# A change to a kernel

A Trainium2 kernel in raw Bass. Each change is traced through the code before it is run; then its result is given, and at the end why.

## The inputs

From the reference program:

~~~python
kernel_name = 'mk_audio_tower_d2_tok_audfeat512_r4_ba1c73'
~~~

The reference program's inputs, by name, type and shape:

~~~text
x: float32 [32, 750, 64]
L0_tok_W: float32 [1024, 128]
L0_tok_b: float32 [128]
L0_tok_gamma: float32 [128]
L0_tok_beta: float32 [128]
L0_attn_A_log: float32 [128, 16]
L0_attn_ln_gamma: float32 [128]
L0_attn_ln_beta: float32 [128]
L0_attn_delta_W: float32 [128, 1]
L0_attn_delta_b: float32 [1]
L0_attn_B_W: float32 [128, 2048]
L0_attn_B_b: float32 [2048]
L0_attn_C_W: float32 [128, 2048]
L0_attn_C_b: float32 [2048]
L0_attn_D_W: float32 [128, 128]
L0_attn_D_b: float32 [128]
L0_attn_D_scale: float32 [128]
L0_attn_key_W: float32 [128, 64]
L0_attn_key_b: float32 [64]
L0_attn_recall_W: float32 [64, 128]
L0_attn_recall_b: float32 [128]
L0_attn_gate_W: float32 [128, 1]
L0_attn_gate_b: float32 [1]
L0_attn_M: float32 [64, 64]
L0_ffn_w_gating: float32 [128, 6]
L0_ffn_gamma: float32 [128]
L0_ffn_w1: float32 [6, 128, 512]
L0_ffn_w2: float32 [6, 512, 128]
L1_attn_qkv_w: float32 [384, 128]
L1_attn_qkv_b: float32 [384]
L1_attn_rpb: float32 [16, 13]
L1_attn_proj_w: float32 [128, 128]
L1_attn_proj_b: float32 [128]
L1_ffn_router_w: float32 [11, 128]
L1_ffn_W1: float32 [6, 128, 341]
L1_ffn_b1: float32 [6, 341]
L1_ffn_W2: float32 [6, 341, 128]
L1_ffn_b2: float32 [6, 128]
~~~

## The kernel

This version passes the check below. Parts that the changes do not touch are left out, as marked.

~~~python
import math
from contextlib import ExitStack
import concourse.bass as bass
from concourse import mybir
def audio_tower(nc, t, out):
    f32 = mybir.dt.float32
    f32r = mybir.dt.float32r
    ALU = mybir.AluOpType
    ACT = mybir.ActivationFunctionType
    AX = mybir.AxisListType.X
    B, L, D = out.shape
    CB = 4
    NCH = B // CB
    NP = NCH // 2
    CT = CB * L
    TOK = B * L
    G = L + 1
    NS = 16
    NE = 6
    HID = 512
    HT = HID // D
    FF = 341
    FT = 3
    FR = FF - 2 * D
    K = 7
    HEADS = 16
    OH = K * HEADS
# ... lines 28 to 45 left out
    with ctx:
        def sb(name, shape, dt=f32):
            return ctx.enter_context(nc.sbuf_tensor("s_" + name, shape, dt))
        def sem(name):
            return ctx.enter_context(nc.semaphore(name))
        xfm = sb("xfm", [128, TOK])
        xnfm = sb("xnfm", [128, TOK])
        H = sb("H", [L, B, D])
        cols = sb("cols", [128, NCOL])
        rows = sb("rows", [128, 4, D])
        ident = sb("ident", [128, 128])
        wprep = sb("wprep", [128, 6, 128])
        w_D = sb("w_D", [128, 128])
        w_mem = sb("w_mem", [128, 128])
        MR = sb("MR", [64, 128])
        keyb = sb("keyb", [64, 1])
        unused = sb("unused", [128, 2])
        mem_b = sb("mem_b", [128, 1])
        stat = sb("stat", [L, 2, CB, 6])
        mv = sb("mv", [L, 2, CB, 2])
        rstd = sb("rstd", [L, 2, CB])
# ... lines 67 to 73 stand in the diff
        A_half = sb("A_half", [128, NS])
        A_neg = sb("A_neg", [128, NS])
        A_c = sb("A_c", [128, NS])
        gate = sb("gate", [L, B])
        slot = sb("slot", [L, B], mybir.dt.uint32)
        R_COLS = 10 * TOK + 1
        R = sb("R", [128, R_COLS])
        psum = ctx.enter_context(nc.psum_tensor("psum", [128, 8, 512], f32))
        x_sorted = nc.dram_tensor("x_sorted", (NTILE * TS, D), f32, kind="Internal").ap()
# ... lines 83 to 86 left out
        def take(*shape, parts=128):
            n = 1
            for s in shape:
                n *= s
            view = R[0:parts, taken[0]:taken[0] + n]
            taken[0] += n
            assert taken[0] <= R_COLS
            if len(shape) > 1:
                ax = "abcd"[:len(shape)]
                view = view.rearrange("p (" + " ".join(ax) + ") -> p " + " ".join(ax),
                                      **{x: s for x, s in zip(ax, shape)})
            return view
        def bank(b, parts=128, n=CT):
            return psum[0:parts, b, 0:n]
        def bank_tm(b):
            return psum[0:L, b, 0:CB * D].rearrange("p (j d) -> p j d", j=CB)
# ... lines 103 to 111 left out
        def wait_apart(eng, s, value):
            eng.wait_ge(s, value)
            eng.sem_inc(apart, 1)
# ... lines 115 to 133 left out
        def fm(tile, c):
            return tile[:, bass.ds(c * CT, CT)]
        def seqs(tile, c):
            return tile[:, bass.ds(c * CB, CB), :]
        def col(name, k=0):
            return cols[:, at[name] + k:at[name] + k + 1]
        class Norm:
            def __init__(self, tag, n):
# ... lines 142 to 147 left out
                self.xT_free = sem(tag + "_xT_free")
        def norm_stats(dve, nm, step, src, u):
# ... lines 150 to 154 left out
            ins.then_inc(nm.var_ready, 1)
        def norm_pool(pool, nm, step, u, c, ready, two):
# ... lines 157 to 159 left out
            if two:
# ... lines 161 to 164 left out
                step.add(pool.tensor_tensor(pa[:, u, :], pa[:, u, :], mv[:, u, :, 1], ALU.mult))
                step.wait(True)
                step.add(pool.tensor_scalar(pa[:, u, :], pa[:, u, :], 1.0, EPS, ALU.mult, ALU.add))
                step.wait()
                wait_apart(pool, nm.xs1_ready, c + 1)
                last = pool.tensor_tensor(rstd2[:, u, :], pa[:, u, :], mhalf[:, :], ALU.pow)
            last.then_inc(ready, 1)
        def norm_apply(dve, nm, u, c, two=False):
            dve.wait_ge(nm.xT_ready, nm.n * (c + 1))
# ... lines 174 to 180 stand in the diff
            wait_apart(act, nm.xs_ready, c + 1)
# ... lines 182 to 191 stand in the diff
                if w:
                    pe.wait_ge(nm.xs1_ready, c + 3)
                else:
                    pe.wait_ge(nm.xs_ready, c + 1)
# ... lines 196 to 208 stand in the diff
                    ins = act.activation(fm(xnfm, c), bank(b), ACT.Identity, scale=scale, bias=bias)
                ins.then_inc(nm.xT_free, 1)
        fresh()
        w_emb = take(4, 2, D)
# ... lines 213 to 218 stand in the diff
        nA0 = sem("a_var0_ready"), sem("a_rstd0_ready")
        xg_ready = [sem("xg_ready0"), sem("xg_ready1")]
        y_mm = sem("y_mm")
        y_fm_ready = sem("y_fm_ready")
        yT_ready = sem("yT_ready")
        yT_free = sem("yT_free")
        fresh()
        bufB = take(2, TOK)
        bufC = take(2, TOK)
        th = take(2, TOK)
        ea = take(TOK)
# ... lines 230 to 237 stand in the diff
        part = sb("part", [128, 2, NH])
        mean = sb("mean", [128, 2])
        skip_b = sb("skip_b", [128, 1])
        delta_mm, delta_act, delta_read = sem("delta_mm"), sem("delta_act"), sem("delta_read")
        wBC_ready = [sem("wBC_ready0"), sem("wBC_ready1")]
        bc_mm = sem("bc_mm")
        bc_free = sem("bc_free")
        C_ready = sem("C_ready")
        th_ready, ea_ready, ra_ready = sem("th_ready"), sem("ea_ready"), sem("ra_ready")
# ... lines 247 to 252 left out
        Y = xnfm
        sig = take(2, CT)
        cF = take(2, CT)
        lgx = take(2, CT)
# ... lines 257 to 273 left out
        prio = sb("prio", [128, 16])
# ... lines 275 to 278 left out
        before = take(L, parts=L)
# ... lines 280 to 289 left out
        tile_e = sb("tile_e", [L, NTILE], mybir.dt.int32)
# ... lines 291 to 313 left out
        taken[0] = R_COLS - B * D
        OG = take(B, D, parts=L)
        assert d_end <= R_COLS - B * D
        fresh()
        w_qkv = take(3, D)
        w_proj = take(D)
        sel = take(K, OH)
        spread = take(K, D, parts=OH)
        rpb_w = take(OH, parts=K)
# ... lines 323 to 329 stand in the diff
        pv_t = take(2, CT)
        mx = take(2, CB, HEADS, parts=L)
        sm = take(2, CB, HEADS, parts=L)
        qb = take(1)
        nE = Norm("e", 1)
        wE_ready, qb_ready = sem("wE_ready"), sem("qb_ready")
        qkv_mm, qkv_ready = sem("qkv_mm"), sem("qkv_ready")
        prod_r, S_mm, S_ready = sem("at_prod"), sem("S_mm"), sem("S_ready")
        ST_ready, sub_done, exp_done, P_ready = sem("ST_ready"), sem("sub_done"), sem("exp_done"), sem("P_ready")
# ... lines 339 to 341 left out
        v1 = take(NE, FF)
# ... lines 343 to 348 left out
        fh = take(3, FT, CT)
        facc = take(CT)
        ftmp = take(2, CT)
        fo = take(2, CB, D, parts=L)
        srep = take(CB)
        z = take(8, 16, parts=CB)
        zs = take(8, parts=CB)
        euler = take(NPART, parts=CB)
        bias_added = sem("bias_added")
        wcT = take(CB, parts=NPART)
        ew = take(NE, CB)
        ewT = take(CB, parts=NE)
        bb = take(CB)
# ... lines 362 to 367 stand in the diff
        pv_add = sem("pv_add")
        facc_add = sem("facc_add")
        f_mm, f_free = sem("f_mm"), sem("f_free")
        fo_mm, fo_free = sem("fo_mm"), sem("fo_free")
        fT_ready, out_ready = sem("fT_ready"), sem("out_ready")
        out_done = [sem("out_done0"), sem("out_done1")]
        FFN = ([(1, e, j) for e in (0, 1, 2) for j in range(FT)]
               + [(2, e, j) for e in (0, 1) for j in range(FT)]
               + [(1, 3, j) for j in range(FT)] + [(2, 2, j) for j in range(FT)]
# ... lines 377 to 381 left out
        def _(sp):
# ... lines 383 to 386 left out
            sp.dma_start(ident[:, :], t["ident"]).then_inc(wload, 16)
# ... lines 388 to 395 left out
            with sp.Fori(1, NP) as i:
                for u in range(2):
                    sp.wait_ge(y_mm, i * 2 + u + 1)
                    sp.dma_start(xg[:, u], t["xg"][bass.ds(i * 2 + u, 1)].rearrange("a p j n -> (a p) j n"))\
                        .then_inc(xg_ready[u], 16)
            with sp.Fori(0, NS // 2) as i:
                for u in range(2):
                    sp.wait_ge(w_split, i * 2 + u + 1)
                    sp.dma_start(wBC[:, u], t["wBC"][bass.ds(i * 2 + u, 1)].rearrange("a p w d -> (a p) w d"))\
# ... lines 405 to 408 left out
            for dst, name in ((before, "before"), (thr, "thr"), (tile_no, "tile_no"), (rest, "rest")):
                sp.dma_start(dst, t[name]).then_inc(w12_ready, 16)
            sp.wait_ge(scat_done, 16 * B)
            with sp.Fori(0, NTILE // 2) as i:
                for u in range(2):
                    sp.wait_ge(xT_mm, i * 2 + u + 1)
                    sp.dma_start(xt[:, u], x_sorted[bass.ds((i * 2 + u) * TS, TS)]).then_inc(xt_ready[u], 16)
            sp.wait_ge(stage_done, 4 * 4)
            for dst, name in ((w_qkv, "w_qkv"), (w_proj, "w_proj"), (sel, "sel"), (spread, "spread"),
                              (rpb_w, "rpb_w"), (posc, "posc")):
                sp.dma_start(dst, t[name]).then_inc(wE_ready, 16)
            for dst, name in ((v1, "v1"), (v2, "v2"), (v2b, "v2b"), (b1b, "b1b"), (b2, "b2"), (pw, "pw"),
                              (pwb, "pwb")):
                sp.dma_start(dst, t[name]).then_inc(wF_ready, 16)
            with sp.Fori(0, NP) as i:
                for u in range(2):
                    sp.wait_ge(out_ready, i * 2 + u + 1)
                    sp.dma_start(out[bass.ds((i * 2 + u) * CB, CB)].rearrange("b l d -> l b d"), fo[:, u])\
# ... lines 427 to 430 left out
        def _(pool):
# ... lines 432 to 446 left out
            def split_x(i):
                for u in range(2):
                    c = i * 2 + u
                    wait_apart(pool, nA.xT_free, 2 + 2 * c + 2)
                    pool.tensor_tensor(fm(xn_lo, c), fm(xnfm, c), fm(xn_hi, c).bitcast(f32), ALU.subtract)\
# ... lines 452 to 467 left out
            def split_weights(i):
                for u in range(2):
# ... lines 470 to 472 left out
                    pool.tensor_copy(w_hi[:, u], wBC[:, u]).then_inc(w_hi_ready, 1)
                    pool.wait_ge(w_hi_ready, n + 1)
                    pool.tensor_tensor(w_lo[:, u], wBC[:, u], w_hi[:, u].bitcast(f32), ALU.subtract)\
# ... lines 476 to 487 left out
            for b in range(B):
                pool.indirect_dma_start(x_sorted, bass.IndirectOffsetOnAxis(ap=slot[:, b:b + 1], axis=0),
                                        XN[:, b, :], None).then_inc(scat_done, 16)
            with pool.Fori(0, NTILE // 2) as i:
                for u in range(2):
                    wait_apart(pool, ot_ready, i * 2 + u + 3)
                    pool.dma_start(y_sorted[bass.ds((i * 2 + u) * TS, TS)], ot[:, u]).then_inc(ot_stored[u], 16)
# ... lines 495 to 497 left out
            def gather(c):
                if c >= 2:
                    pool.wait_ge(og_ready[c % 2], 16 * CB * (c // 2))
                for b in range(c * CB, (c + 1) * CB):
                    pool.indirect_dma_start(OG[:, b, :], None, y_sorted,
                                            bass.IndirectOffsetOnAxis(ap=slot[:, b:b + 1], axis=0))\
# ... lines 504 to 507 left out
            def add_experts(f, lo, hi, first_wait=None):
                for layer, e, j in FFN[lo:hi]:
                    if (layer, j) == (2, FT - 1):
                        if e == 0 and first_wait is not None:
# ... lines 512 to 520 left out
            def pool_chunk(c, u, att=True, ffn=True, out=True, nxt=True, gathers=()):
                f = c - 1
                if ffn:
                    pool.wait_ge(rt_max, f + 1)
                    pool.tensor_tensor(z[:, 1, 0:NPART], euler, z[:, 0, 0:NPART], ALU.pow).then_inc(rt_exp, 1)
                if att:
                    wait_apart(pool, nE.xs_ready, c + 1)
                    h = seqs(H, c)
# ... lines 529 to 531 left out
                if ffn:
                    add_experts(f, 0, 17, c - 1 if out else None)
                if att and nxt:
                    rstd_e(c + 1, 1 - u)
                if att:
                    for o in range(1, K):
                        wait_apart(pool, pb_free, c * K + o + 1)
                        pool.tensor_tensor(pv[:, u], pv[:, u], pv_t[:, o % 2], ALU.add).then_inc(pv_add, 1)
                        if ffn:
                            add_experts(f, 16 + o, 17 + o)
                        if o < K - 1:
                            wait_apart(pool, pv_add, c * (K - 1) + o)
                    if ffn:
                        add_experts(f, 23, 27)
                    wait_apart(pool, nF.var_ready, c + 1)
# ... lines 547 to 552 stand in the diff
            gather(2)
            gather(3)
            pool_chunk(0, 0, ffn=False, out=False, gathers=(4, 5))
            before_1 = step.n
            pool_chunk(1, 1, out=False, gathers=(6, 7))
            for i in step.loop(NP - 2, 2 * (step.n - before_1)):
                for u in range(2):
                    pool_chunk(i * 2 + 2 + u, u)
            pool_chunk(NCH - 2, 0)
            pool_chunk(NCH - 1, 1, nxt=False)
            pool_chunk(NCH, 0, att=False)
            stage_end(pool, 5)
        @block.scalar
        def _(act):
# ... lines 567 to 569 left out
            act.sem_inc(nA.xT_free, 2)
            act.sem_inc(C_ready, 2)
            def load_table(func, k):
                act.activation(unused[:, k:k + 1], ident[:, 0:1], func)
            def bias_copy(i):
                for u in range(2):
                    act.wait_ge(y_mm, i * 2 + u + 3)
                    act.wait_ge(yT_ready, i * 2 + u + 1)
                    act.activation(y_fm[:, u], bank(u), ACT.Identity, bias=col("tok_b"), scale=1.0)\
                        .then_inc(y_fm_ready, 1)
            def norms_fm(i):
                for u in range(2):
                    norm_second(act, nA, u, i * 2 + u)
                for u in range(2):
                    norm_copies(act, nA, u, i * 2 + u, (4, 5), col("ln_gamma"), col("ln_beta"), hi=xn_hi)
# ... lines 585 to 593 left out
            act.activation(dl[:, 1:1 + TOK], dl[:, 1:1 + TOK], ACT.Ln, bias=1.0, scale=1.0).then_inc(delta_act, 1)
            stage_end(act, 1)
            act.sem_inc(bc_free, 2)
            def decays(i):
                for u in range(2):
                    n = i * 2 + u
                    wait_apart(act, th_free, n + 1)
                    act.activation(th[:, u], dl[:, 1:1 + TOK], ACT.Tanh, scale=A_half[:, bass.ds(n, 1)])\
                        .then_inc(th_ready, 1)
                    wait_apart(act, ea_free, n + 1)
                    act.activation(ea, dl[:, 1:1 + TOK], ACT.Exp, scale=A_neg[:, bass.ds(n, 1)])\
                        .then_inc(ea_ready, 1)
                    wait_apart(act, ra_free, n + 1)
                    act.activation(ra[:, u], dl[:, 0:TOK], ACT.Exp, scale=A_pos[:, bass.ds(n, 1)])\
                        .then_inc(ra_ready, 1)
            def half(tile, u, h):
                return tile[:, u, h * HB * CT:(h + 1) * HB * CT].rearrange("p (s n) -> p s n", s=HB)
            def silus(i):
                for u in range(2):
                    n = i * 2 + u
                    act.wait_ge(B_free, n + 1)
                    for h in range(NH):
                        wait_apart(act, bc_mm, n * 2 * NH + h + 1)
                        act.activation(half(bufB, u, h), psum[:, h * HB:(h + 1) * HB, 0:CT], ACT.Silu,
                                       bias=cols[:, bass.ds(n + at["B_b"], 1)], scale=1.0,
# ... lines 619 to 621 left out
                    for h in range(NH):
                        wait_apart(act, bc_mm, n * 2 * NH + NH + h + 1)
                        act.activation(half(bufC, u, h), psum[:, h * HB:(h + 1) * HB, 0:CT], ACT.Silu,
                                       bias=cols[:, bass.ds(n + at["C_b"], 1)], scale=1.0).then_inc(bc_free, 1)
# ... lines 626 to 632 left out
            act.sem_inc(nC.xT_free, 2)
            def gates(i):
                for u in range(2):
                    act.wait_ge(hm_mm, i * 2 + u + 1)
                    act.wait_ge(hm_free, i * 2 + u + 1)
                    act.activation(sig[:, u], bank(2 + u), ACT.Sigmoid, bias=col("gate_b"), scale=1.0)\
                        .then_inc(sig_ready, 1)
            def logits_in(i):
                for u in range(2):
                    norm_second(act, nC, u, i * 2 + u, XN)
                for u in range(2):
                    act.wait_ge(lg_mm, i * 2 + u + 1)
                    norm_copies(act, nC, u, i * 2 + u, (6, 7), dst=lgx)
# ... lines 646 to 658 left out
            def gelu(t, u):
                act.wait_ge(hT_mm, t + 1)
                act.wait_ge(h_mm, t + 3)
                act.activation(hid[:, u], psum[:, 2 + u, 0:HID], ACT.Gelu).then_inc(hid_ready, 1)
            def rows_out(t, u, stored=None):
                if stored is not None:
                    act.wait_ge(ot_stored[u], stored)
                act.wait_ge(o_mm, t + 3)
                act.activation(ot[:, u], psum[:, 6 + u, 0:D], ACT.Copy).then_inc(ot_ready, 1)
# ... lines 668 to 679 left out
            act.sem_inc(nE.xT_free, 2)
            act.mul(qb, col("qkv_b"), SCALE).then_inc(qb_ready, 1)
            act.wait_ge(qb_ready, 1)
            norm_copies(act, nE, 0, 0, (7, 7))
            act.sem_inc(nF.xT_free, 2)
            act.sem_inc(f_free, 2)
            def gelus(f, lo, hi):
                for layer, e, j in FFN[lo:hi]:
                    if layer == 1:
                        kk = D if j < 2 else FR
                        if j == 0:
                            act.wait_ge(fo_mm, f * NE + e + 1)
                        wait_apart(act, f_mm, (f * NE + e) * FT + j + 1)
                        act.activation(fh[0:kk, e % 3, j], bank(j % 2 if e % 2 == 0 else (j + 1) % 2, kk), ACT.Gelu,
                                       bias=col("b1", 2 * e + j) if j < 2 else b1b[:, e:e + 1], scale=1.0)\
                            .then_inc(f_free, 1)
            def act_chunk(c, u, att=True, ffn=True, nxt=True):
                f = c - 1
                if att:
                    for k, b in enumerate((6, 7, 3)):
                        act.wait_ge(qkv_mm, c * 3 + k + 1)
                        act.activation(qkv[:, u, k], bank(b), ACT.Identity,
                                       bias=qb if k == 0 else col("qkv_b", k),
# ... lines 703 to 711 stand in the diff
                    if ffn:
                        load_table(ACT.Gelu, 1)
                if ffn:
                    gelus(f, 9, 17)
                if att:
                    act.wait_ge(PT_ready, c + 1)
                    act.activation(P_fm[:, u], bank(3, OH), ACT.Copy).then_inc(P_fm_ready, 1)
                if ffn:
                    gelus(f, 17, NF)
# ... lines 721 to 729 stand in the diff
                    act_chunk(i * 2 + u, u)
            act_chunk(NCH - 2, 0)
            act_chunk(NCH - 1, 1, nxt=False)
            act_chunk(NCH, 0, att=False)
            stage_end(act, 5)
        @block.vector
        def _(dve):
            step = Tally(dve, dve_step)
            dve.wait_ge(wload, N_PREP)
# ... lines 739 to 748 left out
            step.add(dve.tensor_scalar(A_half[:, :], A_inj[:, :], 0.5, None, ALU.mult))
            step.add(dve.tensor_scalar(A_neg[:, :], A_inj[:, :], -1.0, None, ALU.mult))
            step.add(dve.reciprocal(A_c[:, :], A_inj[:, :]))
            step.wait()
            step.add(dve.tensor_scalar(A_c[:, :], A_c[:, :], 0.5, None, ALU.mult))
            dve.wait_ge(prep_mm, 1)
            dve.tensor_copy(MR[:, :], psum[0:64, 7, 0:D]).then_inc(prep_cp, 1)
            dve.wait_ge(prep_mm, 2)
            step.add(dve.tensor_copy(w_mem[:, :], psum[:, 7, 0:D]))
# ... lines 758 to 764 stand in the diff
                    for j in range(CB):
                        step.add(dve.bn_stats(stat[:, u, j, :], src[:, j, :]))
                    step.wait(True)
                    for j in range(CB):
                        ins = dve.bn_aggr(mv[:, u, j, :], stat[:, u, j, :])
                    ins.then_inc(nA0[0], 1)
                for u in range(2):
                    c = i * 2 + u
                    src = bank_tm(2 + u)
                    dve.wait_ge(nA0[1], c + 1)
                    for j in range(CB):
                        ins = dve.tensor_scalar(yn[:, u, j, :], src[:, j, :], mv[:, u, j, 0:1], rstd[:, u, j:j + 1],
                                                ALU.subtract, ALU.mult)
                    ins.then_inc(yT_free, 1)
                    dve.wait_ge(yT_free, 2 + c + 1)
                    step.add(dve.tensor_tensor(yn[:, u], yn[:, u], row(0), ALU.mult))
                    step.wait()
                    step.add(dve.tensor_tensor(seqs(H, c), yn[:, u], row(1), ALU.add))
                    step.wait(True)
                    norm_stats(dve, nA, step, seqs(H, c), u)
# ... lines 785 to 790 stand in the diff
                    dve.wait_ge(delta_mm, c + 1)
                    dve.tensor_scalar(dl[:, bass.ds(c * CT + 1, CT)], bank(6 + u), col("delta_b"), 0.0, ALU.add, ALU.min)\
                        .then_inc(delta_read, 1)
            dve.memset(dl[:, 0:1], 0.0)
# ... lines 795 to 802 stand in the diff
            stage_end(dve, 1)
            dve.sem_inc(th_free, 2)
            dve.sem_inc(ea_free, 1)
            dve.sem_inc(ra_free, 2)
            dve.sem_inc(B_free, 2)
            for i in step.loop(NS // 2, 2 * 5):
                for u in range(2):
                    n = i * 2 + u
                    dve.wait_ge(th_ready, n + 1)
# ... lines 812 to 817 left out
                for u in range(2):
# ... lines 819 to 824 left out
                    dve.scalar_tensor_tensor(bufB[:, u], bufB[:, u], mean[:, u:u + 1], th[:, u],
                                             ALU.subtract, ALU.mult).then_inc(th_free, 1)
# ... lines 827 to 830 left out
                    step.add(dve.scalar_tensor_tensor(bufC[:, u], bufB[:, u], A_c[:, bass.ds(n, 1)], bufC[:, u],
# ... lines 832 to 836 left out
            for h in range(NH):
                dve.wait_ge(skip_mm, h + 1)
                y3 = Y[:, h * HB * CT:(h + 1) * HB * CT].rearrange("p (s n) -> p s n", s=HB)
                dve.scalar_tensor_tensor(y3, psum[:, h * HB:(h + 1) * HB, 0:CT], skip_b[:, 0:1], y3, ALU.add, ALU.add)
# ... lines 841 to 844 left out
            def memory_read(i):
                for u in range(2):
# ... lines 847 to 849 left out
                    step.add(dve.scalar_tensor_tensor(cF[:, u], bank(u), mem_b[:, 0:1], sig[:, u], ALU.add, ALU.mult))
                    step.wait()
                    dve.sem_inc(hm_free, 1)
                    dve.tensor_tensor(cF[:, u], cF[:, u], fm(Y, c), ALU.add).then_inc(cF_ready, 1)
            def onto_stream(i):
                for u in range(2):
                    c = i * 2 + u
                    dve.wait_ge(cT_ready, c + 3)
                    step.add(dve.tensor_tensor(seqs(H, c), bank_tm(4 + u), seqs(H, c), ALU.add))
                    step.wait()
                    dve.sem_inc(cT_free, 1)
                    norm_stats(dve, nC, step, seqs(H, c), u)
# ... lines 862 to 865 left out
            def logits_tm(i):
                for u in range(2):
                    c = i * 2 + u
                    dve.wait_ge(lg_mm, c + 3)
                    dve.tensor_copy(lg[:, bass.ds(c * CB, CB), :],
                                    psum[0:L, 6 + u, LG0:LG0 + CB * NE].rearrange("p (j e) -> p j e", j=CB))\
# ... lines 872 to 890 left out
            dve.tensor_tensor(lg, lg, per_e(r1), ALU.subtract).then_inc(rt_a, 1)
# ... lines 892 to 901 left out
            tt(cand, ex, cand, ALU.subtract)
# ... lines 903 to 924 left out
            n_all = psum[0:L, 1, 0:NE]
# ... lines 926 to 931 left out
            tt(start, start, n_tiles, ALU.subtract)
            step.add(dve.scalar_tensor_tensor(base, start, float(TS), psum[0:L, 0, 0:NE], ALU.mult, ALU.add))
# ... lines 934 to 944 left out
            def tile_in(t, u):
                dve.wait_ge(h_mm, t + 1)
                dve.wait_ge(xT_mm, t + 3)
                dve.tensor_scalar(xeT[:, u], psum[:, u, 0:TS], col("ffn_gamma"), None, ALU.mult).then_inc(xeT_ready, 1)
            def hidden_copy(t, u):
                dve.wait_ge(o_mm, t + 1)
                dve.wait_ge(hT_mm, t + 3)
                dve.tensor_copy(hidT[:, u].rearrange("p j t -> p (j t)"), psum[:, 4 + u, 0:HID]).then_inc(hidT_ready, 1)
# ... lines 953 to 961 left out
            def first_experts(c, u):
                dve.wait_ge(og_ready[u], 8 * CB * (c - u) + 16 * CB)
                g = gate[:, bass.ds(c * CB, CB)].rearrange("p (j o) -> p j o", o=1).to_broadcast([L, CB, D])
                step.add(dve.tensor_tensor(seqs(OG, c), seqs(OG, c), g, ALU.mult))
                step.wait()
                step.add(dve.tensor_tensor(seqs(H, c), seqs(H, c), seqs(OG, c), ALU.add))
                step.wait(True)
                norm_stats(dve, nE, step, seqs(H, c), u)
# ... lines 970 to 990 left out
            def ts(o, a, x, y, p, q=None):
                if q is None:
# ... lines 993 to 1005 left out
            def weigh_experts(f, lo, hi):
                for layer, e, j in FFN[lo:hi]:
                    if (layer, j) == (2, FT - 1):
# ... lines 1009 to 1011 left out
                        dve.tensor_tensor(ftmp[:, e % 2].rearrange("p (j l) -> p j l", j=CB),
                                          bank((2, 4)[e % 2]).rearrange("p (j l) -> p j l", j=CB), w, ALU.mult)\
                            .then_inc(fo_free, 1)
            def store_chunk(g, u, turn):
                dve.wait_ge(fT_ready, g + 1)
                dve.wait_ge(out_done[u], 16 * (turn + 1))
                dve.tensor_tensor(fo[:, u], bank_tm(6), seqs(H, g), ALU.add).then_inc(out_ready, 1)
            def dve_chunk(c, u, turn, att=True, ffn=True, out=True, nxt=True):
                f = c - 1
                if ffn:
                    dve.wait_ge(lgt_mm, f + 1)
                    ts(zz[0], psum[0:CB, 5, 448:448 + NPART], 1.0 / L, None, ALU.mult)
                    red(s1[0], zz[0], ALU.max)
                    dve.tensor_scalar(zz[0], zz[0], s1[0], None, ALU.subtract).then_inc(rt_max, 1)
                if att:
                    dve.wait_ge(qkv_ready, c * 3 + 3)
                    q3, k3 = (qkv[:, u, k].rearrange("p (j l) -> p j l", j=CB) for k in (0, 1))
                    p4 = prod.rearrange("p o (j l) -> p o j l", j=CB)
                    for lo, w0 in ((0, 0), (E1, L - K)):
                        dve.tensor_tensor(
                            p4[:, :, :, lo:lo + E0],
                            q3[:, :, lo:lo + E0].rearrange("p (o j) l -> p o j l", o=1).to_broadcast([D, K, CB, E0]),
                            k3[:, :, w0:w0 + K].rearrange("p j (o l) -> p o j l", l=1).to_broadcast([D, K, CB, E0]),
                            ALU.mult)
# ... lines 1036 to 1041 stand in the diff
                    step.add(dve.reciprocal(s1[1], s1[1]))
                    step.wait()
                    ts(zz[1], zz[1], s1[1], None, ALU.mult)
                    first_largest(zz[1], s1[2], zz[2])
                    step.add(dve.scalar_tensor_tensor(zz[3], zz[2], -2.0, zz[1], ALU.mult, ALU.add))
                    step.wait()
                    first_largest(zz[3], s1[3], zz[4])
                    step.add(dve.tensor_tensor(zz[2], zz[2], zz[4], ALU.add))
                    tt(s1[4], s1[2], s1[3], ALU.add)
# ... lines 1051 to 1055 left out
                if att:
                    s4 = psum[0:L, 5, 0:CB * OH].rearrange("p (j o h) -> p j h o", j=CB, o=K)
# ... lines 1058 to 1061 left out
                    dve.tensor_tensor(p4, s4, per_head(mx[:, u]), ALU.subtract).then_inc(sub_done, 1)
                if ffn:
                    dve.wait_ge(wcT_mm, f + 1)
                    dve.tensor_copy(wcT, psum[0:NPART, 5, 460:460 + CB]).then_inc(wcT_ready, 1)
                if att:
# ... lines 1067 to 1072 left out
                if ffn:
                    dve.wait_ge(ew_mm, f + 1)
                    step.add(dve.tensor_copy(ewT, psum[0:NE, 5, 488:488 + CB]))
                    step.add(dve.tensor_copy(ew, psum[:, 5, 464:464 + NE * CB].rearrange("p (e b) -> p e b", e=NE)))
# ... lines 1077 to 1081 left out
                    dve.tensor_copy(bb, psum[:, 5, 492:492 + CB]).then_inc(ew_ready, 1)
                    dve.wait_ge(ew_ready, f + 1)
                    weigh_experts(f, 0, 17)
                if att and nxt:
                    first_experts(c + 1, 1 - u)
                if att:
                    for o in range(K):
# ... lines 1089 to 1092 left out
                        for dst, a, b in windowed(u, o, bank(6 + o % 2), 2, dst_t):
                            ins = dve.tensor_tensor(dst, a, b, ALU.mult)
                        ins.then_inc(pb_free, 1)
                        if ffn:
                            weigh_experts(f, 17 + o, 18 + o)
                    if ffn:
# ... lines 1099 to 1101 left out
                    step.add(dve.tensor_tensor(seqs(H, c), bank_tm(3), seqs(H, c), ALU.add))
                    step.wait(True)
                    norm_stats(dve, nF, step, seqs(H, c), u)
                    if nxt:
                        normed_e(c + 1, 1 - u)
                    dve.wait_ge(nF.rstd_ready, c + 1)
                    norm_apply(dve, nF, u, c)
                if ffn:
                    weigh_experts(f, 27 if att else 17, NF)
                if att:
                    dve.wait_ge(nF.xT_free, c + 3)
                    dve.tensor_reduce(srep, fm(xnfm, c).rearrange("p (b l) -> p b l", b=CB), AX, ALU.add)\
# ... lines 1114 to 1116 left out
            dve_chunk(0, 0, 0, ffn=False, out=False)
# ... lines 1118 to 1124 left out
            dve_chunk(NCH, 0, NP, att=False)
# ... lines 1126 to 1128 left out
        def _(pe):
# ... lines 1130 to 1133 left out
            def embed(i):
                for u in range(2):
# ... lines 1136 to 1139 left out
                    for n in range(8):
                        j, h = n // 2, n % 2
                        ins = pe.matmul(bank(u).rearrange("p (b l) -> p b l", b=CB), w_emb[:, j, h, :],
                                        x4[:, j, :, h:h + L], start=(n == 0), stop=(n == 7))
                    ins.then_inc(y_mm, 1)
            def to_tm(i):
                for u in range(2):
# ... lines 1147 to 1149 left out
                    for j in range(CB):
                        ins = pe.transpose(bank_tm(2 + u)[:, j, :], y_fm[:, u, j * L:(j + 1) * L], ident[:, :])
                    ins.then_inc(yT_ready, 1)
            def to_fm(nm, i, banks):
                for u in range(2):
                    norm_transposes(pe, nm, u, i * 2 + u, banks)
            def delta(i):
                for u in range(2):
                    c = i * 2 + u
                    pe.wait_ge(nA.xT_free, 2 + 2 * c + 2)
                    pe.wait_ge(delta_read, c + 1)
                    pe.matmul(bank(6 + u), wprep[:, 1, :], fm(xnfm, c), start=True, stop=True).then_inc(delta_mm, 1)
# ... lines 1162 to 1166 left out
            pe.matmul(psum[0:64, 7, 0:D], wprep[0:64, 4, 0:64], wprep[0:64, 5, :], start=True, stop=True)\
                .then_inc(prep_mm, 1)
            pe.wait_ge(prep_cp, 1)
            pe.matmul(psum[:, 7, 0:D], wprep[0:64, 3, :], MR[:, :], start=True, stop=True)
            pe.matmul(psum[:, 7, D:D + 1], MR[:, :], keyb[:, :], start=True, stop=True).then_inc(prep_mm, 1)
# ... lines 1172 to 1180 left out
            def states(i):
                for u in range(2):
                    n = i * 2 + u
                    pe.wait_ge(w_split, 2 + n + 1)
                    for k in range(2):
                        for h in range(NH):
                            pe.wait_ge(bc_free, n * 2 * NH + k * NH + h + 1)
                            for c in range(h * HB, (h + 1) * HB):
                                a, b = c * CT, (c + 1) * CT
                                pe.matmul(bank(c), w_hi[:, u, k, :], xn_lo[:, a:b], start=True, stop=False)
                                pe.matmul(bank(c), w_lo[:, u, k, :], xn_hi[:, a:b], start=False, stop=False)
                                ins = pe.matmul(bank(c), w_hi[:, u, k, :], xn_hi[:, a:b], start=False, stop=True)
# ... lines 1193 to 1196 left out
            for c in range(NCH):
                pe.matmul(bank(c), w_D[:, :], xfm[:, c * CT:(c + 1) * CT], start=True, stop=False)
            for u in range(2):
                pe.wait_ge(prod_ready, NS - 1 + u)
                for c in range(NCH):
                    ins = pe.matmul(bank(c), ident[:, :], bufC[:, u, c * CT:(c + 1) * CT], start=False, stop=(u == 1))
# ... lines 1203 to 1207 left out
            def read_memory(i):
                for u in range(2):
                    c = i * 2 + u
                    pe.wait_ge(hm_free, c + 1)
                    pe.matmul(bank(u), w_mem[:, :], fm(Y, c), start=True, stop=True)
                    pe.matmul(bank(2 + u), wprep[:, 2, :], fm(Y, c), start=True, stop=True).then_inc(hm_mm, 1)
            def memory_tm(i):
                for u in range(2):
# ... lines 1216 to 1218 left out
                    for j in range(CB):
                        ins = pe.transpose(bank_tm(4 + u)[:, j, :], cF[:, u, j * L:(j + 1) * L], ident[:, :])
                    ins.then_inc(cT_ready, 1)
            def logits(i):
                for u in range(2):
                    c = i * 2 + u
                    pe.wait_ge(nC.xT_free, 2 + c + 1)
                    pe.wait_ge(lg_free, c + 1)
                    for j in range(CB):
                        ins = pe.matmul(psum[0:L, 6 + u, LG0 + j * NE:LG0 + (j + 1) * NE],
# ... lines 1229 to 1246 left out
            pe.matmul(psum[0:L, 0, 0:NE], before, row_n, start=True, stop=True)
            pe.matmul(psum[0:L, 1, 0:NE], ones, row_n, start=True, stop=True).then_inc(cnt_mm, 1)
            def tile_in(t, u):
                pe.wait_ge(xt_ready[u], 8 * (t - u) + 16)
                pe.transpose(psum[:, u, 0:TS], xt[:, u], ident[:, :]).then_inc(xT_mm, 1)
            e_new = [pe.alloc_register("e_new0"), pe.alloc_register("e_new1")]
            e_old = [pe.alloc_register("e_old0"), pe.alloc_register("e_old1")]
            def next_expert(t, u, keep=True):
                if keep:
                    pe.reg_mov(e_old[u], e_new[u])
                pe.reg_load(e_new[u], tile_e[0:1, bass.ds(t, 1)])
            def expert(reg):
                return pe.snap(reg, min_val=0, max_val=NE - 1)
            def layer1(t, u, e):
                pe.wait_ge(xeT_ready, t + 1)
                pe.wait_ge(hid_ready, t + 1)
                pe.matmul(psum[:, 2 + u, 0:HID], xeT[:, u], w1[:, bass.ds(e, 1), :].rearrange("p a h -> p (a h)"),
                          start=True, stop=True).then_inc(h_mm, 1)
            def turn(t, u):
                pe.wait_ge(hid_ready, t + 3)
                for j in range(HT):
                    ins = pe.transpose(psum[:, 4 + u, j * TS:(j + 1) * TS], hid[:, u, j * D:(j + 1) * D], ident[:, :])
                ins.then_inc(hT_mm, 1)
            def layer2(t, u, e):
                pe.wait_ge(hidT_ready, t + 1)
                pe.wait_ge(ot_ready, t + 1)
                for j in range(HT):
                    ins = pe.matmul(psum[:, 6 + u, 0:D], hidT[:, u, j], w2[:, bass.ds(e, 1), j].rearrange("p a d -> p (a d)"),
# ... lines 1275 to 1301 left out
            layer2(NTILE - 2, 0, expert(e_new[0]))
            layer2(NTILE - 1, 1, expert(e_new[1]))
            stage_end(pe, 4)
            pe.sem_inc(nE.xT_ready, 2)
            norm_transposes(pe, nE, 0, 0, (7, 7))
            pe.wait_ge(wE_ready, 6 * 16)
            pe.sem_inc(nF.xT_ready, 2)
            pe.sem_inc(fo_mm, 3)
            def ffn(f, lo, hi):
# ... lines 1311 to 1319 stand in the diff
                            pe.wait_ge(f_free, 2 + (f * NE + e) * FT + FT)
                        w = v2[:, e, j, :] if j < 2 else v2b[:, e, :]
                        ins = pe.matmul(bank((2, 4)[e % 2]), w, fh[0:kk, e % 3, j], start=(j == 0), stop=(j == FT - 1))
                        if j == FT - 1:
                            ins.then_inc(fo_mm, 1)
            def result_tm(g):
                pe.wait_ge(facc_add, g * NE + NE + 2)
                for j in range(CB):
                    ins = pe.transpose(bank_tm(6)[:, j, :], facc[:, j * L:(j + 1) * L], ident[:, :])
                ins.then_inc(fT_ready, 1)
            def pe_chunk(c, u, att=True, ffn_=True, out=True, nxt=True):
                f = c - 1
                if att:
                    pe.wait_ge(nE.xT_free, c + 3)
                    for k, b in enumerate((6, 7, 3)):
                        pe.matmul(bank(b), w_qkv[:, k, :], fm(xfm, c), start=True, stop=True).then_inc(qkv_mm, 1)
                if ffn_:
                    pe.wait_ge(srep_ready, f + 1)
                    pe.matmul(psum[0:CB, 5, 448:448 + NPART], srep, smallw[:, NE:NE + NPART], start=True, stop=True)\
                        .then_inc(lgt_mm, 1)
                    ffn(f, 0, 2)
                for o in range(K):
                    if att:
                        pe.wait_ge(prod_r, c * K + o + 1)
                        pe.matmul(bank(3, OH), sel[:, o, :], prod[:, o], start=(o == 0), stop=False)
                    if ffn_:
                        ffn(f, 2 + o, 3 + o)
                if att:
                    pe.matmul(bank(3, OH), rpb_w, posc, start=False, stop=True).then_inc(S_mm, 1)
                if out:
                    result_tm(c - 2)
                if ffn_:
                    wait_apart(pe, wc_ready, f + 1)
                    pe.transpose(psum[0:NPART, 5, 460:460 + CB], z[:, 5, 0:NPART], ident[0:CB, 0:CB]).then_inc(wcT_mm, 1)
                    ffn(f, 9, 11)
# ... lines 1355 to 1361 stand in the diff
                    ffn(f, 11, 14)
                    pe.wait_ge(wcT_ready, f + 1)
                    for e in range(NE):
                        pe.matmul(psum[:, 5, 464 + e * CB:464 + (e + 1) * CB], pwb[:, e, :], wcT, start=True, stop=True)
                    pe.matmul(psum[0:NE, 5, 488:488 + CB], pw, wcT, start=True, stop=True).then_inc(ew_mm, 1)
                    ffn(f, 14, 16)
                    pe.wait_ge(ewT_ready, f + 1)
                    pe.matmul(psum[:, 5, 492:492 + CB], b2, ewT, start=True, stop=True).then_inc(bb_mm, 1)
                    ffn(f, 16, 17)
                if att:
                    pe.wait_ge(P_ready, c + 1)
                    for j in range(CB):
                        ins = pe.transpose(psum[0:OH, 3, j * L:(j + 1) * L], P_tm[:, u, j], ident[0:L, 0:L])
                    ins.then_inc(PT_ready, 1)
                if ffn_:
                    ffn(f, 17, 19)
                if att:
                    pe.wait_ge(P_fm_ready, c + 1)
                    for o in range(K):
# ... lines 1381 to 1384 left out
                        pe.matmul(bank(6 + o % 2), spread[:, o, :], P_fm[:, u], start=True, stop=True).then_inc(pb_mm, 1)
                        if ffn_:
                            ffn(f, 19 + o, 20 + o)
                    if ffn_:
                        ffn(f, 26, 28)
# ... lines 1390 to 1393 left out
                    ins.then_inc(proj_mm, 1)
                    if ffn_:
                        ffn(f, 28, 32)
                    if nxt:
                        norm_transposes(pe, nE, 1 - u, c + 1, (7, 7))
                    if ffn_:
                        ffn(f, 32, NF)
                    norm_transposes(pe, nF, u, c, (5, 5))
                elif ffn_:
# ... lines 1403 to 1408 stand in the diff
                    pe_chunk(i * 2 + u, u)
            pe_chunk(NCH - 2, 0)
            pe_chunk(NCH - 1, 1, nxt=False)
            pe_chunk(NCH, 0, att=False)
            pe.wait_ge(out_ready, NCH - 1)
            result_tm(NCH - 1)
            stage_end(pe, 5)
def kernel(**inp):
    import numpy as np
# ... lines 1418 to 1420 left out
    B, S, C = a["x"].shape
    L = (S - 16) // 8 + 1
    G, D, CB, NS, NE, K, HEADS = L + 1, 128, 4, 16, 6, 7, 16
# ... lines 1424 to 1442 left out
    t["ident"] = np.eye(128, dtype=f)
# ... lines 1444 to 1451 left out
    TOK = B * L
# ... lines 1453 to 1478 left out
    t["v1"] = c_(v.transpose(1, 0, 2))
# ... lines 1480 to 1483 left out
    parts = [(6,), (5, 1), (4, 2), (4, 1, 1), (3, 3), (3, 2, 1), (3, 1, 1, 1), (2, 2, 2), (2, 2, 1, 1),
             (2, 1, 1, 1, 1), (1, 1, 1, 1, 1, 1)]
# ... lines 1486 to 1498 left out
~~~

## The check

Each version is built for the chip and then run in the instruction-level simulator with its race detector on. The run must end, and the outputs must be finite and agree with the reference within bounds. A version can fail by a data race, a semaphore race, a deadlock, NaN or inf, wrong values, a read of memory that it has not written, or a refusal by the build. The simulator fills memory that was never written with NaN and refuses most reads of bytes that still belong to an earlier tile.

## Change 1, to the kernel above

~~~diff
--- before.py
+++ after.py
@@ -67,7 +67,7 @@
         rstd2 = sb("rstd2", [L, 2, CB])
         pa = sb("pa", [L, 2, CB])
         mhalf = sb("mhalf", [L, CB])
-        xs = sb("xs", [L, 2, 2, CB, D])
+        xs = sb("xs", [L, 2, CB, D])
         smallw = sb("smallw", [128, 32])
         A_pos = sb("A_pos", [128, NS])
         A_inj = sb("A_inj", [128, NS])
@@ -174,7 +174,7 @@
             if two:
                 dve.wait_ge(nm.xs1_ready, c + 1)
             for j in range(CB):
-                ins = dve.tensor_scalar(xs[:, u, 0, j, :], H[:, bass.ds(c * CB + j, 1), :].rearrange("p a d -> p (a d)"),
+                ins = dve.tensor_scalar(xs[:, u, j, :], H[:, bass.ds(c * CB + j, 1), :].rearrange("p a d -> p (a d)"),
                                         mv[:, u, j, 0:1], rstd[:, u, j:j + 1], ALU.subtract, ALU.mult)
             ins.then_inc(nm.xs_ready, 1)
         def norm_second(act, nm, u, c, keep=None):
@@ -182,10 +182,10 @@
             if keep is None:
                 wait_apart(act, nm.xT_ready, nm.n * (c + 1))
             for j in range(CB):
-                dst = xs[:, u, 1, j, :]
+                dst = xs1[:, u, j, :]
                 if keep is not None:
                     dst = keep[:, bass.ds(c * CB + j, 1), :].rearrange("p a d -> p (a d)")
-                ins = act.activation(dst, xs[:, u, 0, j, :], ACT.Identity, scale=rstd2[:, u, j:j + 1], bias=0.0)
+                ins = act.activation(dst, xs[:, u, j, :], ACT.Identity, scale=rstd2[:, u, j:j + 1], bias=0.0)
             ins.then_inc(nm.xs1_ready, 1)
         def norm_transposes(pe, nm, u, c, banks):
             for w in range(nm.n):
@@ -196,13 +196,15 @@
                 pe.wait_ge(nm.xT_free, nm.n * c + w + 1)
                 b = banks[w if nm.n == 2 else u]
                 for j in range(CB):
-                    ins = pe.transpose(psum[:, b, j * L:(j + 1) * L], xs[:, u, w, j, :], ident[0:L, 0:L])
+                    ins = pe.transpose(psum[:, b, j * L:(j + 1) * L], (xs1 if w else xs)[:, u, j, :], ident[0:L, 0:L])
                 ins.then_inc(nm.xT_ready, 1)
         def norm_copies(act, nm, u, c, banks, scale=None, bias=None, dst=xfm, hi=None):
             for w in range(nm.n):
                 wait_apart(act, nm.xT_ready, 2 * nm.n + nm.n * c + w + 1)
                 b = banks[w if nm.n == 2 else u]
                 if w == 0:
+                    if nm.n == 1 and hi is not None:
+                        act.activation(fm(hi, c), bank(b), ACT.Copy)
                     ins = act.activation(dst[:, u] if dst is lgx else fm(dst, c), bank(b), ACT.Copy)
                 else:
                     act.activation(fm(hi, c), bank(b), ACT.Identity, scale=scale, bias=bias)
@@ -213,6 +215,7 @@
         xg = take(2, 4, CB * G)
         y_fm = take(2, CT)
         yn = take(2, CB, D, parts=L)
+        xs1 = take(2, CB, D, parts=L)
         zeros = take(NTILE * D)
         zeros_ready, fill_done = sem("zeros_ready"), sem("fill_done")
         nA = Norm("a", 2)
@@ -230,8 +233,10 @@
         ra = take(2, TOK)
         dl = take(1 + TOK)
         wBC = sb("wBC", [128, 2, 2, D])
-        w_hi = sb("w_hi", [128, 2, 2, D], f32r)
-        w_lo = sb("w_lo", [128, 2, 2, D], f32r)
+        split_hi = sb("split_hi", [128, NE * FF], f32r)
+        split_lo = sb("split_lo", [128, NE * FF], f32r)
+        w_hi, w_lo = (x[:, 0:4 * D].rearrange("p (u k d) -> p u k d", u=2, k=2) for x in (split_hi, split_lo))
+        v1_hi, v1_lo = (x[:, :].rearrange("p (e f) -> p e f", e=NE) for x in (split_hi, split_lo))
         xn_hi = sb("xn_hi", [128, TOK], f32r)
         xn_lo = sb("xn_lo", [128, TOK], f32r)
         w_hi_ready, w_split, x_split = sem("w_hi_ready"), sem("w_split"), sem("x_split")
@@ -323,7 +328,7 @@
         posc = take(CT, parts=K)
         qkv = take(2, 3, CT)
         prod = take(K, CT)
-        S_fm = take(2, CT, parts=OH)
+        S_fm = take(CT, parts=OH)
         P_tm = take(2, CB, OH, parts=L)
         P_fm = take(2, CT, parts=OH)
         pv = take(2, CT)
@@ -362,6 +367,7 @@
         assert taken[0] <= R_COLS - B * D
         nF = Norm("f", 1)
         wF_ready = sem("wF_ready")
+        v1_hi_ready, v1_split, xf_split = sem("v1_hi_ready"), sem("v1_split"), sem("xf_split")
         srep_ready, lgt_mm, rt_max, rt_exp = sem("srep_ready"), sem("lgt_mm"), sem("rt_max"), sem("rt_exp")
         wc_ready, wcT_mm, wcT_ready = sem("wc_ready"), sem("wcT_mm"), sem("wcT_ready")
         ew_mm, ewT_ready, bb_mm, ew_ready = sem("ew_mm"), sem("ewT_ready"), sem("bb_mm"), sem("ew_ready")
@@ -547,6 +553,10 @@
                     norm_pool(pool, nF, step, u, c, nF.rstd_ready, False)
                 if ffn:
                     add_experts(f, 27 if att else 17, NF)
+                if att:
+                    wait_apart(pool, nF.xT_free, c + 3)
+                    pool.tensor_tensor(fm(xn_lo, c), fm(xnfm, c), fm(xn_hi, c).bitcast(f32), ALU.subtract)\
+                        .then_inc(xf_split, 1)
             gather(0)
             gather(1)
             rstd_e(0, 0)
@@ -703,9 +713,12 @@
                                        scale=SCALE if k == 0 else 1.0).then_inc(qkv_ready, 1)
                 if ffn:
                     gelus(f, 0, 9)
+                else:
+                    act.wait_ge(wF_ready, 7 * 16)
+                    act.activation(v1_hi[:, :, :], v1, ACT.Copy).then_inc(v1_hi_ready, 1)
                 if att:
                     act.wait_ge(S_mm, c + 1)
-                    act.activation(S_fm[:, u], bank(3, OH), ACT.Copy).then_inc(S_ready, 1)
+                    act.activation(S_fm, bank(3, OH), ACT.Copy).then_inc(S_ready, 1)
                     load_table(ACT.Exp, 0)
                     act.wait_ge(sub_done, c + 1)
                     act.activation(P_tm[:, u], P_tm[:, u], ACT.Exp).then_inc(exp_done, 1)
@@ -721,9 +734,8 @@
                 if att and nxt:
                     norm_copies(act, nE, 1 - u, c + 1, (7, 7))
                 if att:
-                    norm_copies(act, nF, u, c, (5, 5), dst=xnfm)
+                    norm_copies(act, nF, u, c, (5, 5), dst=xnfm, hi=xn_hi)
             act_chunk(0, 0, ffn=False)
-            act.wait_ge(wF_ready, 7 * 16)
             act_chunk(1, 1)
             with act.Fori(1, NP - 1) as i:
                 for u in range(2):
@@ -758,7 +770,7 @@
             dve.tensor_tensor(mem_b[:, :], psum[:, 7, D:D + 1], col("recall_b"), ALU.add).then_inc(prep_read, 1)
             def row(k):
                 return rows[0:L, k:k + 1, :].to_broadcast([L, CB, D])
-            def stage_a(i):
+            def stage_a(i, delta_of=None):
                 for u in range(2):
                     dve.wait_ge(yT_ready, i * 2 + u + 3)
                     src = bank_tm(2 + u)
@@ -785,6 +797,8 @@
                 for u in range(2):
                     dve.wait_ge(nA.rstd_ready, i * 2 + u + 1)
                     norm_apply(dve, nA, u, i * 2 + u, True)
+                    if u == 0 and delta_of is not None:
+                        delta_arg(delta_of)
             def delta_arg(i):
                 for u in range(2):
                     c = i * 2 + u
@@ -795,8 +809,7 @@
             before_0 = step.n
             stage_a(0)
             for i in step.loop(NP - 1, step.n - before_0):
-                stage_a(i + 1)
-                delta_arg(i)
+                stage_a(i + 1, i)
             delta_arg(NP - 1)
             dve.wait_ge(delta_act, 2)
             step.add(dve.tensor_scalar(dl[:, 1:1 + TOK], dl[:, 1:1 + TOK], 0.5, None, ALU.min))
@@ -1036,6 +1049,9 @@
                     for o in range(K):
                         dve.tensor_tensor(p4[:, o, :, E0:E1], q3[:, :, E0:E1], k3[:, :, o:o + E1 - E0], ALU.mult)\
                             .then_inc(prod_r, 1)
+                if not ffn:
+                    dve.wait_ge(v1_hi_ready, 1)
+                    dve.tensor_tensor(v1_lo[:, :, :], v1, v1_hi[:, :, :].bitcast(f32), ALU.subtract).then_inc(v1_split, 1)
                 if ffn:
                     dve.wait_ge(rt_exp, f + 1)
                     red(s1[1], zz[1], ALU.add)
@@ -1311,9 +1327,14 @@
                 for layer, e, j in FFN[lo:hi]:
                     kk = D if j < 2 else FR
                     if layer == 1:
+                        if (e, j) == (0, 0):
+                            pe.wait_ge(xf_split, f + 1)
                         pe.wait_ge(f_free, (f * NE + e) * FT + j + 1)
-                        pe.matmul(bank(j % 2 if e % 2 == 0 else (j + 1) % 2, kk), v1[:, e, j * D:j * D + kk],
-                                  fm(xnfm, f), start=True, stop=True).then_inc(f_mm, 1)
+                        o = bank(j % 2 if e % 2 == 0 else (j + 1) % 2, kk)
+                        w_hi_, w_lo_ = v1_hi[:, e, j * D:j * D + kk], v1_lo[:, e, j * D:j * D + kk]
+                        pe.matmul(o, w_hi_, fm(xn_lo, f), start=True, stop=False)
+                        pe.matmul(o, w_lo_, fm(xn_hi, f), start=False, stop=False)
+                        pe.matmul(o, w_hi_, fm(xn_hi, f), start=False, stop=True).then_inc(f_mm, 1)
                     else:
                         if j == 0:
                             pe.wait_ge(fo_free, f * NE + e + 1)
@@ -1355,7 +1376,7 @@
                 if att:
                     pe.wait_ge(S_ready, c + 1)
                     for j in range(CB):
-                        ins = pe.transpose(psum[0:L, 5, j * OH:(j + 1) * OH], S_fm[:, u, j * L:(j + 1) * L],
+                        ins = pe.transpose(psum[0:L, 5, j * OH:(j + 1) * OH], S_fm[:, j * L:(j + 1) * L],
                                            ident[0:OH, 0:OH])
                     ins.then_inc(ST_ready, 1)
                 if ffn_:
@@ -1403,6 +1424,7 @@
                     ffn(f, 19, NF)
             pe_chunk(0, 0, ffn_=False, out=False)
             pe.wait_ge(wF_ready, 7 * 16)
+            pe.wait_ge(v1_split, 1)
             pe_chunk(1, 1, out=False)
             with pe.Fori(1, NP - 1) as i:
                 for u in range(2):
~~~

### Trace

**Step 1. The diff, hunk by hunk.**
- `xs` drops its pass axis, to [L, 2, CB, D]. `norm_apply` writes `xs[:, u, j, :]`.
- `norm_second` writes `xs1[:, u, j, :]` or `keep`, and reads `xs`.
- `norm_transposes` reads `xs1` when w is 1. `norm_copies` gains an extra copy into `hi` for n == 1.
- `xs1 = take(2, CB, D, parts=L)` sits in R before `zeros`.
- `w_hi`/`w_lo` become views of `split_hi`/`split_lo`, shared with `v1_hi`/`v1_lo`.
- `S_fm` loses its u axis. New semaphores: `v1_hi_ready`, `v1_split`, `xf_split`.
- Pool forms `xn_lo` at each chunk's end, ScalarE forms `v1_hi` in chunk 0, and the `wF_ready` wait moves there. VectorE forms `v1_lo`.
- `delta_arg` moves between the two `norm_apply` calls of `stage_a`.
- PE layer 1 becomes three f32r matmuls, with waits on `xf_split` and `v1_split`.

**Step 2. Does `xs1` have a writer for every reader?**
Only w == 1 reads it, so n must be 2. nA is `Norm("a", 2)`. nE and nF have n = 1. For nC, `norm_copies(... (6, 7), dst=lgx)` and the wait `nC.xT_free, 2 + c + 1` fit n = 1, and its `norm_second` uses `keep=XN`. So `xs1` is used in stage A alone. PE waits `xs1_ready, c + 3`; the c + 1 wait in `norm_apply` for slot reuse implies a start of 2, so c + 3 means chunk c was written. Reuse: ScalarE waits `xT_ready, nm.n * (c + 1)`. With start 2n, chunk 2 of nA waits for 6 = 4 + 2, so chunk 0 was transposed. That closes it.

**Step 3. Room and aliasing in R.**
With L = 63 and B = 32 (eight banks hold NCH chunks), TOK is 2016 and R_COLS 20161. Stage A takes 1024 + 2048 + 504 + 1024 + 1024 columns, then `zeros` starts at 5624. With NTILE near 22 it ends at about 8440, within R. `dl`, which is written during stage A, starts at 18144, so there is no overlap.
Does the shifted `zeros` meet a new neighbour? It formerly ended near 7416, inside `bufC` (4032 to 8064); now its tail reaches `th`, which ScalarE writes first in `decays`. The fill DMA reads `zeros`, and its `fill_done` wait is in lines left out. If that wait precedes `stage_end(…, 1)`, both regions are covered. This remains a small open risk.

**Step 4. SBUF growth.**
`xs` gives back 1024 words and the split pair grows from 1024 to 4092, net 2044 words or 8176 bytes per partition. The visible tensors come to roughly 40,500 words, about 158 KiB, below the 208 KiB usable. A full total cannot be formed.

**Step 5. Can the split buffers collide?**
`w_hi` and `w_lo` occupy columns 0 to 511 in stage 2. Their last readers are the `states` matmuls. The `v1` writes are in stage 5, after the stage ends. Views such as `w_hi[:, u, k, :]` keep their shapes, and 6 × 341 = 2046 fills `v1_hi` exactly.

**Step 6. Chunk 0 split of v1.**
ScalarE: `act.wait_ge(wF_ready, 7 * 16)`, all seven loads, then the Copy into `v1_hi`, inc 1. VectorE: `dve.wait_ge(v1_hi_ready, 1)`, then the subtraction. It reads `v1` ordered through ScalarE's wait. Both inputs start at partition 0, so the quadrant hazard is absent. Only chunk 0 has `ffn=False`, so each fires once. PE waits `v1_split, 1` before chunk 1.
Is there a cycle? ScalarE does this after the qkv copies, and VectorE after issuing `prod`, which PE needs for `S_mm`. Neither waits on something behind itself. The removed later wait on `wF_ready` is covered by the earlier one on the same queue, so `b1b` is loaded before `gelus`.

**Step 7. nF and the activations' split.**
`norm_copies` issues Copy into `fm(xn_hi, c)`, then Copy into `fm(xnfm, c)` with the `xT_free` inc. The Trainium skill's PSUM page says ScalarE's queue is strict FIFO, so the inc covers both. For nA, n == 2 skips the new branch.
Counts: ScalarE adds 2, then 1 per chunk. Pool waits c + 3: chunk 0 needs 3, chunk 4 needs 7, chunk 7 needs 10, each met only after that chunk's copy. Pool increments `xf_split` to 1, 5, 8. PE at f = 0, 4, 7 waits 1, 5, 8. Only pool increments it. GpSimd operands are all SBUF, each core on its own partitions, and xn_hi arrives through the ScalarE wait.

**Step 8. Does pool's late wait close a cycle?**
In chunk c pool runs `norm_pool`, then `add_experts(f, 27, NF)`, then waits `xT_free`. That needs PE's nF transposes, which need `norm_apply`, which needs `nF.rstd_ready`, given earlier by pool. The expert adds need VectorE's `weigh_experts(f, 27, NF)`, behind `norm_apply`, and PE's `ffn(f, 32, NF)`, before the nF transposes. PE's chunk c + 1 blocks at `xf_split` only after all of that was issued. No cycle. Chunk 8 has no att and needs only value 8, already given.

**Step 9. The three matmuls.**
They go to one bank with start on the first and stop on the last; nothing is issued between them. `f_free` still guards reuse. Widths are 128 or 85, the moving width is 252. The skill's PSUM page mentions float32r matmuls forcing col_grp, with clearing by written quadrants, so a partial M is not ruled out. Operands are f32r on both sides. The dropped lo × lo term is negligible.

**Step 10. Single `S_fm`.**
ScalarE rewrites it in chunk c + 1 after `S_mm, c + 2`. That matmul follows chunk c's transposes on PE, and the TensorE page states matmuls complete in program order. ScalarE also waited `PT_ready, c + 1`, which on PE is later than those transposes too. Closed.

**Step 11. Bank 5 and the moved `delta_arg`.**
Bank 5 is next written by `lgt_mm` after `srep_ready`, which VectorE sets after `nF.xT_free`, behind both reads.
In a stage A trip VectorE now runs `norm_apply` u = 0 of pair i + 1, `delta_arg(i)`, `norm_apply` u = 1. `delta_arg(i)` waits `delta_mm` up to 2i + 2. `delta(i)` needs nA copies of pair i and `delta_read`, none from pair i + 1. If PE issued both transposes of `to_fm` for pair i + 1 before `delta(i)`, the u = 1 transposes would wait on `xs_ready` behind `delta_arg(i)`: a deadlock. If `delta(i)` comes first, all is free. The PE loop's order is in lines 1172 to 1180, left out. `delta_arg` uses no Tally steps, so `step.n` stays the same.

**Step 12. Weighing.**
No printed line shows a failure. The open points are PE's hidden stage A order (deadlock) and the hidden `fill_done` wait (race), the former ranking first. The riskiest new access is PE's read of `xn_lo` and `xn_hi`, closed by `pe.wait_ge(xf_split, f + 1)`. The forecast is a pass.

Verdict before the run: it passes the check (chance of passing: 75 in 100).

### Result

The version passed the check.

## Why change 1 passed

A near version failed with a data race:

~~~text
RaceCondition: Single-core race (core 0)
WRITE(s_xn_hi) without proper synchronization with prior op WRITE(s_xn_hi) which is Activation instruction #14, but this WRITE is only synchronized with Activation instructions through #9.
Prior Instruction I-1417 : ACT Activation out=[dt.float32r@s_xn_hi_set:R[Activation_tmp_1415][[2944, 128], [1, 368]]] in=[dt.float32@psum_set+2048:[[4096, 128], [1, 368]], 0, 1, 0] func=ActivationFunctionType.Copy 
[cut]
~~~

From that version to this one:

~~~diff
--- before.py
+++ after.py
@@ -204,5 +204,5 @@
                 b = banks[w if nm.n == 2 else u]
                 if w == 0:
-                    if hi is not None:
+                    if nm.n == 1 and hi is not None:
                         act.activation(fm(hi, c), bank(b), ACT.Copy)
                     ins = act.activation(dst[:, u] if dst is lgx else fm(dst, c), bank(b), ACT.Copy)
~~~

The easiest place to break was `norm_copies`, which now has two places that write `fm(hi, c)`. In a two-pass norm (`nA`), pass w = 1 already writes it with `ACT.Identity` from bank 5. The new w = 0 copy must therefore stay out of `nA`, and `if nm.n == 1 and hi is not None:` does that. For `nF`, which has one pass, the new copy is the only write of that chunk in `norm_copies`.

Without the `nm.n == 1` test, `nA` writes each chunk of `xn_hi` twice. The message fits. I-1417 is an `ACT.Copy` into `s_xn_hi` from `psum_set+2048`; 2048 / 512 is bank 4, the w = 0 bank of `(4, 5)`. The second write is cut from the message; in the printed code the only other write of those bytes in stage A is the w = 1 Identity.

The wait before it, on `nm.xT_ready`, counts PE transposes. Those wait for `nm.xT_free` at `nm.n * c + w + 1` with 2 added at the start, so they do not prove that this chunk's w = 0 copy is done.

The rule comes from the message: on ScalarE, a second write to the same bytes needs a wait that proves the first complete, or an explicit drain, between the two ("only synchronized with Activation instructions through #9"), although the code issues both from ScalarE. No chip run is shown.

The trace in hindsight. The forecast was right. Step 7 touched the deciding line, "For nA, n == 2 skips the new branch", without tracing the double write.

Steps 3, 4 and 9 used wrong sizes. The message prints rows of 2944 and 368 columns, so L is 92.
- Step 3: "With L = 63" and "R_COLS 20161": 92 and 29441. "`zeros` starts at 5624": 6784. "`dl` … starts at 18144": 26496. "now its tail reaches `th`": `bufC` is 5888 to 11776, so at the trace's own 22 tiles `zeros` ends at 9600, still inside `bufC`.
- Step 4: "about 158 KiB": the large printed tensors alone make 210,932 bytes, near the usable limit of about 212,800.
- Step 9: "moving width is 252": 368.

Step 7's "so the inc covers both" held in the simulator, since Pool's read of `xn_hi` behind that inc raised no race; the FIFO statement it cites speaks of queueing, not of completion. Steps 3 and 11 rested on left-out lines; the pass settles the `fill_done` race and the `delta_arg` deadlock for the simulator only.

To carry over. When a helper shared by one-pass and two-pass callers gains a write to an optional destination, check each caller for a second write to the same bytes, and whether any wait between the two proves the first complete.
